# A change to a kernel

A Trainium2 kernel in raw Bass. Each change is traced through the code before it is run; then its result is given, and at the end why.

## The inputs

From the reference program:

~~~python
kernel_name = 'mk_adaln_ffn_d2_seqx_r8_55b6e7'
~~~

The reference program's inputs, by name, type and shape:

~~~text
x: float32 [128, 32, 512]
itok_B_2_6: int32 [128]
itok_B_4_50: int32 [128]
L0_cond_W_gate: float32 [1376, 512]
L0_cond_W_up: float32 [1376, 512]
L0_cond_W_down: float32 [512, 1376]
L0_cond_A_gate: float32 [1, 16, 16, 512]
L0_cond_B_gate: float32 [1, 16, 1376, 16]
L0_cond_A_up: float32 [1, 16, 16, 512]
L0_cond_B_up: float32 [1, 16, 1376, 16]
L0_cond_A_down: float32 [1, 16, 16, 1376]
L0_cond_B_down: float32 [1, 16, 512, 16]
L0_ffn_weight: float32 [512, 512]
L0_ffn_bias: float32 [512]
L1_cond_A: float32 [64, 512, 16]
L1_cond_B: float32 [64, 16, 512]
L1_ffn_lora_A: float32 [8, 16, 512]
L1_ffn_lora_B: float32 [8, 512, 16]
L1_ffn_W: float32 [512, 512]
L1_ffn_bias: float32 [512]
L1_ffn_lora_weights: float32 [8]
~~~

## The kernel

This version passes the check below. Parts that the changes do not touch are left out, as marked.

~~~python
from contextlib import ExitStack
import numpy as np
import concourse.bass as bass
from concourse import mybir
BATCH, SEQ, H = 128, 32, 512
F = 1376
RANK = 16
R0, R1 = 16, 64
N_LORA = 8
P = 128
TOKENS = BATCH * SEQ
G = TOKENS // P
GB = P // SEQ
KC = H // P
CHUNKS = [(1024, 352), (0, 512), (512, 512)]
BLOCKS = [(f, min(P, F - f)) for f in range(0, F, P)]
NBLK = len(BLOCKS)
CHUNK_BLOCKS = [range(8, 11), range(0, 4), range(4, 8)]
NC = len(CHUNKS)
T_AT = CHUNKS[0][1]
RING_LAG = [0, -1, 1]
ACT_SLOT = [0, 1, 0]
ACTT_SLOT = [0, 4, 0]
AW = KC * 2 * RANK
ADW = NBLK * RANK
GR = GB * RANK
GW = F + 2 * GR
GU_BANK = [(0, 1), (2, 0), (1, 2)]
MW = H + GR
MH = MW // 2
# ... lines 31 to 33 left out
ROWS_RING = 3
f32 = mybir.dt.float32
f32r = mybir.dt.float32r
i32 = mybir.dt.int32
ALU = mybir.AluOpType
ACT = mybir.ActivationFunctionType
def constants():
    p = np.arange(P)
    ident = np.eye(P, dtype=np.float32)
    own = (p[:, None] // SEQ == np.arange(GR)[None, :] // RANK) * np.float32(LORA0_SCALE)
    own_tok = np.concatenate([own, own], axis=1).astype(np.float32)
    own_row = (p[:, None] // (2 * RANK) == p[None, :] // SEQ).astype(np.float32)
    idx = np.zeros((P, 11), np.float32)
    for b in range(GB):
        idx[:, b] = RANK * ((p % GR) // RANK == b)
        idx[:, 5 + b] = RANK * (p // (2 * RANK) == b)
    idx[:, 4] = idx[:, 9] = p % RANK
    idx[:, 10] = p
    return np.concatenate([ident, own_tok, own_row, idx], axis=1).astype(np.float32)
CONST_W = 3 * P + 11
def build_adaln_ffn(nc, xT, x, wgu, signT, wd, bd, btab, atab, la, lbT, lw, w1T, a1, b1tab,
                    bias0, bias1, id0, id1, consts, sb_table, c_table, out):
    ctx = ExitStack()
    with ctx:
        base = (nc.sbuf_base + 31) // 32 * 32
        cursor = [base]
        def place(name, shape, dtype, at=None):
            n = 4 * int(np.prod(shape[1:]))
            n = (n + 31) // 32 * 32
            if at is None:
                at = cursor
            t = nc.alloc_sbuf_tensor_at(name, shape, dtype, offset=at[0])
            at[0] += n
            return t
# ... lines 68 to 71 left out
        down_at = [cursor[0]]
        down_sb = place("down_sb", [P, NBLK, 2, MW], f32r)
        down_end = cursor[0]
        xT_raw = place("xT_raw", [P, KC, P], f32)
        xT_sb = place("xT_sb", [P, KC, 2, P], f32r)
        a_raw = place("a_raw", [P, GB, AW + ADW], f32)
        t_own = place("t_own", [P, 2, 2, GR], f32)
        tT_sb = place("tT_sb", [P, 2, 2, P], f32r)
        loop_at = [cursor[0]]
        b_raw = place("b_raw", [P, 1024], f32)
        b_sb = [place(f"b_sb{c}", [P, 2 * w], f32r) for c, (_, w) in enumerate(CHUNKS)]
        b_end = cursor[0]
        x_sb = place("x_sb", [P, H], f32)
        x1T_sb = place("x1T_sb", [P, KC, 2, P], f32r)
        act_sb = place("act_sb", [P, 2, 512], f32)
        actT_sb = place("actT_sb", [P, 8, 2, P], f32r)
        td_own = place("td_own", [P, 2, GR], f32)
# ... lines 89 to 94 left out
        c_sb = place("c_sb", [P, 2, H], f32r)
        b1_raw = place("b1_raw", [P, GB, KC * RANK], f32)
        b1_sb = place("b1_sb", [P, KC, GB, 2, RANK], f32r)
        loop_end = cursor[0]
        bias_sb = place("bias_sb", [P, 2, H], f32)
        const_sb = place("const_sb", [P, CONST_W], f32)
        idx_rows = place("idx_rows", [P, 2, G], i32)
        idx_feat = place("idx_feat", [P, 2, BATCH], i32)
        now = place("now", [P, 2 * GB + 4], i32)
        now_a, now_b1 = now[:, 0:GB], now[:, GB:2 * GB]
        now_b, now_sb, now_c, zero = (now[:, 2 * GB + n:2 * GB + n + 1] for n in range(4))
        assert cursor[0] <= nc.sbuf_usable_end, (cursor[0], nc.sbuf_usable_end)
        ident = const_sb[:, 0:P]
        own_tok = const_sb[:, P:2 * P]
        own_row = const_sb[:, 2 * P:3 * P]
        idx_c = const_sb[:, 3 * P:CONST_W]
        wg_a = wg_sb[:, :, :, F:GW].rearrange("p h k (b r) -> p h b k r", b=GB)
        down_a = down_sb[:, :, :, H:MW].rearrange("p n h (b r) -> p h b n r", b=GB)
        def in_place(name, shape, at):
            whole = nc.alloc_sbuf_tensor_at(name + "_raw", shape, f32, offset=at[0])
            return whole, place(name + "_lo", shape, f32r, at)
# ... lines 116 to 139 left out
        wd_hi = nc.alloc_sbuf_tensor_at("wd_hi", [P, KC, F], f32r, offset=wu_at)
        def bank(name):
            return ctx.enter_context(nc.psum_tensor(name, [P, 512], f32))
        gu_ps = [bank("gu0_ps"), bank("gu1_ps"), bank("gu2_ps")]
        y_ps = [bank("y0_ps"), bank("y1_ps")]
        actT_ps, x1T_ps, mix_ps = bank("actT_ps"), bank("x1T_ps"), bank("mix_ps")
        t1_ps, tdT_ps, tT_ps = mix_ps[:, 0:2 * P], mix_ps[:, 0:P], mix_ps[:, 2 * P:4 * P]
        out_ps = x1T_ps
        ring_ps = [y_ps[0], y_ps[1], actT_ps, x1T_ps]
        def sem(name):
            return ctx.enter_context(nc.semaphore(name))
        names = ("const_in", "bias_in", "id_in", "sign_in", "bd_in", "la_in", "lb_in", "w1_in",
                 "sign_done", "wd_hi", "wd_lo", "bd_hi", "bd_lo", "la_hi", "la_lo", "lb_scaled", "lb_hi", "lb_lo",
                 "ids_done", "dve_step", "down_mm", "down_hi", "down_lo", "sbd_mm", "sbd_out", "weff_mm", "weff_sum",
                 "weff_hi", "weff_lo", "a1_hi", "a1_lo", "c_mm", "c_out", "w_hi", "w_lo", "silu_ready")
        S = {n: sem("pro_" + n) for n in names}
# ... lines 156 to 158 left out
        wu_in = [sem(f"pro_wu_in{k}") for k in range(KC)]
        rows_free = [sem(f"pro_rows_free{k}") for k in range(ROWS_RING)]
        names = ("xT_in", "xT_hi", "xT_lo", "x_in", "x_biased", "gate_mm", "up_mm", "silu_done", "act_done",
                 "act_tr", "actT_hi", "actT_lo", "down_mm", "a_in", "a_hi", "a_lo", "ad_hi", "ad_lo", "t_mm",
                 "t_masked", "t_tr", "tT_hi", "tT_lo", "td_masked", "td_tr", "tdT_hi", "tdT_lo", "y_mm", "x1_done",
                 "x1_tr", "x1T_hi", "x1T_lo", "x1_biased", "b1_in", "b1_hi", "b1_lo", "t1_mm", "t1_added", "t1_masked",
                 "t1_hi", "t1_lo", "c_in", "c_hi", "c_lo", "out_mm", "out_done", "stored", "b_in", "b_hi", "b_lo",
                 "sbd_in", "sbd_hi", "sbd_lo", "idx", "idx_a")
        L = {n: sem(n) for n in names}
        block = ctx.enter_context(nc.Block())
        def after(engine, semaphore, count):
            if not isinstance(count, int) or count > 0:
                engine.wait_ge(semaphore, count)
        def hi(t):
            return t.bitcast(f32)
        def rows_stored(engine):
            for k in range(ROWS_RING):
                engine.wait_ge(rows_free[k], 16 * len(range(k, 10, ROWS_RING)))
        @block.sync
        def _(sp):
# ... lines 179 to 203 left out
            def load_xT(g):
                after(sp, L["xT_lo"], g)
                sp.dma_start(xT_raw[:], xT[bass.ds(g * P, P), :].rearrange("p (k t) -> p k t", k=KC)
                             ).then_inc(L["xT_in"], 16)
            def load_x(g):
                after(sp, L["stored"], 16 * g)
                sp.dma_start(x_sb[:], x[bass.ds(g * P, P), :]).then_inc(L["x_in"], 16)
            def store(g):
                sp.wait_ge(L["out_done"], g + 1)
                sp.dma_start(out[bass.ds(g * P, P), :], x_sb[:]).then_inc(L["stored"], 16)
            load_xT(1)
            sp.wait_ge(S["down_mm"], NBLK)
# ... lines 216 to 223 left out
            store(G - 1)
            sp.wait_ge(L["stored"], 16 * G)
        @block.gpsimd
        def _(pool):
            pool.dma_start(const_sb[:], consts).then_inc(S["const_in"], 16)
            pool.dma_start(id_raw[:, 0, :], id0.to_broadcast([P, BATCH])).then_inc(S["id_in"], 16)
            pool.dma_start(id_raw[:, 1, :], id1.to_broadcast([P, BATCH])).then_inc(S["id_in"], 16)
            nc.gpsimd.memset(zero, 0).then_inc(S["ids_done"], 1)
            pool.wait_ge(S["ids_done"], 5)
            def gather(dst, index, table, signal):
                nc.gpsimd.indirect_dma_start(
                    out=dst, out_offset=None, in_=table,
                    in_offset=bass.IndirectOffsetOnAxis(ap=index, axis=0)).then_inc(signal, 16)
            def gather_a(g):
                after(pool, L["ad_lo"], g)
                nc.gpsimd.tensor_copy(now_a, idx_feat[:, 0, bass.ds(g * GB, GB)]).then_inc(L["idx_a"], 1)
                pool.wait_ge(L["idx_a"], 1)
                pool.sem_clear(L["idx_a"])
                for b in range(GB):
                    gather(a_raw[:, b, :], now_a[:, b:b + 1], atab, L["a_in"])
            def indices(g, prev, nxt):
                n = 0
                if nxt is not None:
                    after(pool, L["b_lo"], nxt * NC)
                    nc.gpsimd.tensor_copy(now_b, idx_rows[:, 0, bass.ds(nxt, 1)]).then_inc(L["idx"], 1)
                    n += 1
                if g is not None:
                    after(pool, L["sbd_lo"], g)
                    nc.gpsimd.tensor_copy(now_sb, idx_rows[:, 0, bass.ds(g, 1)]).then_inc(L["idx"], 1)
                    after(pool, L["b1_lo"], g)
                    nc.gpsimd.tensor_copy(now_b1, idx_feat[:, 1, bass.ds(g * GB, GB)]).then_inc(L["idx"], 1)
                    n += 2
                if prev is not None:
                    after(pool, L["out_mm"], prev)
                    nc.gpsimd.tensor_copy(now_c, idx_rows[:, 1, bass.ds(prev, 1)]).then_inc(L["idx"], 1)
                    n += 1
                pool.wait_ge(L["idx"], n)
                pool.sem_clear(L["idx"])
            def gather_b(g, c):
                if c > 0:
                    pool.wait_ge(L["b_lo"], g * NC + c)
                    nc.gpsimd.tensor_tensor(now_b, now_b, zero, ALU.add).then_inc(L["idx"], 1)
                    pool.wait_ge(L["idx"], 1)
                    pool.sem_clear(L["idx"])
                gather(b_raw[:, 0:2 * CHUNKS[c][1]], now_b, btab[c], L["b_in"])
            def add_bias0(g):
                pool.wait_ge(L["x_in"], 16 * g + 16)
                nc.gpsimd.tensor_tensor(x_sb[:], x_sb[:], bias_sb[:, 0, :], ALU.add).then_inc(L["x_biased"], 1)
            def add_bias1(g):
                pool.wait_ge(L["x1_tr"], g + 1)
                nc.gpsimd.tensor_tensor(x_sb[:], x_sb[:], bias_sb[:, 1, :], ALU.add).then_inc(L["x1_biased"], 1)
            def step(g, prev, nxt):
                indices(g, prev, nxt)
# ... lines 277 to 291 left out
                    add_bias1(prev)
                if nxt is not None:
                    gather_b(nxt, 2)
            gather_a(0)
            pool.dma_start(bias_sb[:, 0, :], bias0.to_broadcast([P, H])).then_inc(S["bias_in"], 16)
            pool.dma_start(bias_sb[:, 1, :], bias1.to_broadcast([P, H])).then_inc(S["bias_in"], 16)
            nc.gpsimd.tensor_copy(now_b, idx_rows[:, 0, 0:1]).then_inc(L["idx"], 1)
            pool.wait_ge(L["idx"], 1)
            pool.sem_clear(L["idx"])
            pool.wait_ge(S["sbd_mm"], 2)
            for c in range(NC):
                gather_b(0, c)
            pool.wait_ge(S["down_mm"], NBLK)
            rows_stored(pool)
            pool.wait_ge(S["bias_in"], 32)
            step(0, None, 1)
            with pool.Fori(1, G - 1) as g:
# ... lines 309 to 312 left out
        def _(act):
            def copy(o, i):
                return nc.scalar.copy(o, i)
            def split_xT(g):
                act.wait_ge(L["xT_in"], 16 * g + 16)
                after(act, L["up_mm"], g * NC)
                copy(xT_sb[:, :, 0, :], xT_raw[:]).then_inc(L["xT_hi"], 1)
            def split_a(g):
                act.wait_ge(L["a_in"], 16 * GB * g + 16 * GB)
                after(act, L["t_mm"], g)
                copy(wg_a[:, 0], a_raw[:, :, 0:AW].rearrange("p b (k r) -> p b k r", k=KC)).then_inc(L["a_hi"], 1)
            def split_ad(g):
                act.wait_ge(L["a_in"], 16 * GB * g + 16 * GB)
                after(act, L["down_mm"], g * NC)
                copy(down_a[:, 0], a_raw[:, :, AW:].rearrange("p b (n r) -> p b n r", n=NBLK)).then_inc(L["ad_hi"], 1)
            def split_b(g, c):
                act.wait_ge(L["b_in"], 16 * (g * NC + c) + 16)
                after(act, L["up_mm"], (g - 1) * NC + c + 1)
                copy(b_sb[c][:], b_raw[:, 0:2 * CHUNKS[c][1]]).then_inc(L["b_hi"], 1)
            def split_sbd(g):
                act.wait_ge(L["sbd_in"], 16 * g + 16)
                after(act, L["y_mm"], g)
                copy(sbd_sb[:], row_raw[:]).then_inc(L["sbd_hi"], 1)
            def split_b1(g):
                act.wait_ge(L["b1_in"], 16 * GB * g + 16 * GB)
                after(act, L["t1_mm"], g)
                copy(b1_sb[:, :, :, 0, :].rearrange("p k b r -> p b k r"),
                     b1_raw[:].rearrange("p b (k r) -> p b k r", k=KC)).then_inc(L["b1_hi"], 1)
            def split_c(g):
                act.wait_ge(L["c_in"], 16 * g + 16)
                copy(c_sb[:, 0, :], c_raw[:]).then_inc(L["c_hi"], 1)
            def silu(g, c):
                w = CHUNKS[c][1]
                act.wait_ge(L["gate_mm"], g * NC + c + 1)
                after(act, L["act_tr"], g * NC + RING_LAG[c])
                nc.scalar.activation(act_sb[:, ACT_SLOT[c], 0:w], gu_ps[GU_BANK[c][0]][:, 0:w], ACT.Silu
                                     ).then_inc(L["silu_done"], 1)
            def split_actT(g, c):
                n = len(CHUNK_BLOCKS[c])
                act.wait_ge(L["act_tr"], g * NC + c + 1)
                after(act, L["down_mm"], g * NC + RING_LAG[c])
                copy(actT_sb[:, ACTT_SLOT[c]:ACTT_SLOT[c] + n, 0, :],
                     actT_ps[:, 0:n * P].rearrange("p (n t) -> p n t", n=n)).then_inc(L["actT_hi"], 1)
            def split_t(g):
                act.wait_ge(L["t_tr"], g + 1)
                after(act, L["up_mm"], g * NC)
                copy(tT_sb[:, 0, :, :], tT_ps.rearrange("p (u t) -> p u t", u=2)).then_inc(L["tT_hi"], 1)
            def split_td(g):
                act.wait_ge(L["td_tr"], g + 1)
                after(act, L["y_mm"], g)
                copy(tdT_sb[:, 0, :], tdT_ps).then_inc(L["tdT_hi"], 1)
            def split_x1(g):
                act.wait_ge(L["x1_tr"], g + 1)
                after(act, L["t1_mm"], g)
                copy(x1T_sb[:, :, 0, :], x1T_ps[:].rearrange("p (k t) -> p k t", k=KC)).then_inc(L["x1T_hi"], 1)
            def split_up(c):
                f, w = CHUNKS[c]
                for k in range(KC):
                    act.wait_ge(wu_in[k], 16)
                    copy(wu_sb[:, 0, k, f:f + w], wu_raw[:, k, f:f + w]).then_inc(S["w_hi"], 1)
            def split_t1(g):
                act.wait_ge(L["t1_masked"], g + 1)
                after(act, L["out_mm"], g)
                copy(t1_sb[:, 0, :], t1_sum[:]).then_inc(L["t1_hi"], 1)
            def step(g, prev, nxt):
                if g is not None:
# ... lines 379 to 411 left out
            def split_a1(n):
                act.wait_ge(a1_in[n // 4], 16)
                after(act, S["c_mm"], n - A1_RING + 1)
                copy(a1_hi[:, n % A1_RING, :, :], a1_raw[:, n, :, :]).then_inc(S["a1_hi"], 1)
            def split_wd(k):
                act.wait_ge(wd_in[k], 16)
                copy(wd_hi[:, k, :], wd_raw[:, k, :]).then_inc(S["wd_hi"], 1)
            def rows_slot(n):
                after(act, rows_free[n % ROWS_RING], 16 * (n // ROWS_RING))
                return rows_out[:, n % ROWS_RING, :]
# ... lines 422 to 444 left out
            for n, (_, m) in enumerate(BLOCKS):
                act.wait_ge(S["down_mm"], n + 1)
                copy(down_sb[0:m, n, 0, 0:H], ring_ps[(KC + 10 + n) % 4][0:m, :]).then_inc(S["down_hi"], 1)
                if n < KC:
                    act.wait_ge(wg_in[n], 16)
                    copy(wg_sb[:, 0, n, 0:F], wg_raw[:, n, 0:F]).then_inc(S["w_hi"], 1)
                if n == 4:
                    split_xT(0)
# ... lines 453 to 455 left out
                if n == 7:
                    act.wait_ge(S["const_in"], 16)
                    nc.scalar.activation(mix_ps[:, 0:1], ident[:, 0:1], ACT.Silu).then_inc(S["silu_ready"], 1)
            split_up(0)
            rows_stored(act)
# ... lines 461 to 470 left out
        def _(dve):
            def lo(o, whole, high):
                return nc.vector.tensor_tensor(o, whole, hi(high), ALU.subtract)
            steps = [0]
            def link(instruction):
                steps[0] += 1
                instruction.then_inc(S["dve_step"], 1)
                dve.wait_ge(S["dve_step"], steps[0])
            def split_xT(g):
                dve.wait_ge(L["xT_hi"], g + 1)
                lo(xT_sb[:, :, 1, :], xT_raw[:], xT_sb[:, :, 0, :]).then_inc(L["xT_lo"], 1)
            def split_a(g):
                dve.wait_ge(L["a_hi"], g + 1)
                lo(wg_a[:, 1], a_raw[:, :, 0:AW].rearrange("p b (k r) -> p b k r", k=KC), wg_a[:, 0]
                   ).then_inc(L["a_lo"], 1)
            def split_ad(g):
                dve.wait_ge(L["ad_hi"], g + 1)
                lo(down_a[:, 1], a_raw[:, :, AW:].rearrange("p b (n r) -> p b n r", n=NBLK), down_a[:, 0]
                   ).then_inc(L["ad_lo"], 1)
            def split_b(g, c):
                dve.wait_ge(L["b_hi"], g * NC + c + 1)
                lo(b_sb[c][GR:, :], b_raw[GR:, 0:2 * CHUNKS[c][1]], b_sb[c][GR:, :]).then_inc(L["b_lo"], 1)
            def split_sbd(g):
                dve.wait_ge(L["sbd_hi"], g + 1)
                lo(sbd_sb[GR:, :], row_raw[GR:, :], sbd_sb[GR:, :]).then_inc(L["sbd_lo"], 1)
            def split_b1(g):
                dve.wait_ge(L["b1_hi"], g + 1)
                lo(b1_sb[:, :, :, 1, :].rearrange("p k b r -> p b k r"),
                   b1_raw[:].rearrange("p b (k r) -> p b k r", k=KC),
                   b1_sb[:, :, :, 0, :].rearrange("p k b r -> p b k r")).then_inc(L["b1_lo"], 1)
            def split_c(g):
                dve.wait_ge(L["c_hi"], g + 1)
                lo(c_sb[:, 1, :], c_raw[:], c_sb[:, 0, :]).then_inc(L["c_lo"], 1)
            def gated(g, c):
                w = CHUNKS[c][1]
                dve.wait_ge(L["up_mm"], g * NC + c + 1)
                dve.wait_ge(L["silu_done"], g * NC + c + 1)
                a = act_sb[:, ACT_SLOT[c], 0:w]
                nc.vector.tensor_tensor(a, a, gu_ps[GU_BANK[c][1]][:, 0:w], ALU.mult).then_inc(L["act_done"], 1)
            def split_actT(g, c):
                n, at = len(CHUNK_BLOCKS[c]), ACTT_SLOT[c]
                dve.wait_ge(L["actT_hi"], g * NC + c + 1)
                lo(actT_sb[:, at:at + n, 1, :], actT_ps[:, 0:n * P].rearrange("p (n t) -> p n t", n=n),
                   actT_sb[:, at:at + n, 0, :]).then_inc(L["actT_lo"], 1)
            def own_t(g):
                dve.wait_ge(L["t_mm"], g + 1)
                after(dve, L["t_tr"], g)
                t = gu_ps[0][:, T_AT:T_AT + 2 * GR].rearrange("p (b u r) -> p u b r", b=GB, u=2)
                for d in range(2):
                    last = nc.vector.tensor_tensor(t_own[:, :, d, :].rearrange("p u (b r) -> p u b r", b=GB), t,
                                                   own_tok.rearrange("p (u b r) -> p u b r", u=2, b=GB), ALU.mult)
                last.then_inc(L["t_masked"], 1)
            def split_t(g):
                dve.wait_ge(L["tT_hi"], g + 1)
                lo(tT_sb[:, 1, :, :], tT_ps.rearrange("p (u t) -> p u t", u=2), tT_sb[:, 0, :, :]
                   ).then_inc(L["tT_lo"], 1)
            def own_td(g):
                dve.wait_ge(L["down_mm"], g * NC + NC)
                after(dve, L["td_tr"], g)
                for d in range(2):
                    last = nc.vector.tensor_tensor(td_own[:, d, :], y_ps[1][:, H - MH:MH], own_tok[:, 0:GR], ALU.mult)
                last.then_inc(L["td_masked"], 1)
            def split_td(g):
                dve.wait_ge(L["tdT_hi"], g + 1)
                lo(tdT_sb[:, 1, :], tdT_ps, tdT_sb[:, 0, :]).then_inc(L["tdT_lo"], 1)
            def add_y(g):
                dve.wait_ge(L["y_mm"], g + 1)
                dve.wait_ge(L["x_biased"], g + 1)
                nc.vector.tensor_tensor(x_sb[:, 0:MH], x_sb[:, 0:MH], y_ps[0][:, 0:MH], ALU.add)
                nc.vector.tensor_tensor(x_sb[:, MH:H], x_sb[:, MH:H], y_ps[1][:, 0:H - MH],
                                        ALU.add).then_inc(L["x1_done"], 1)
            def split_x1(g):
                dve.wait_ge(L["x1T_hi"], g + 1)
                lo(x1T_sb[:, :, 1, :], x1T_ps[:].rearrange("p (k t) -> p k t", k=KC), x1T_sb[:, :, 0, :]
                   ).then_inc(L["x1T_lo"], 1)
            def split_up(c):
                f, w = CHUNKS[c]
                for k in range(KC):
                    dve.wait_ge(S["w_hi"], KC + c * KC + k + 1)
                    lo(wu_sb[:, 1, k, f:f + w], wu_raw[:, k, f:f + w], wu_sb[:, 0, k, f:f + w]
                       ).then_inc(S["w_lo"], 1)
            def own_t1(g):
                dve.wait_ge(L["t1_mm"], g + 1)
                nc.vector.tensor_copy(t1_sum[:], t1_ps[:, 0:P]).then_inc(L["t1_added"], 1)
                dve.wait_ge(L["t1_added"], 2 * g + 1)
                nc.vector.tensor_tensor(t1_sum[:], t1_sum[:], t1_ps[:, P:2 * P], ALU.add).then_inc(L["t1_added"], 1)
                dve.wait_ge(L["t1_added"], 2 * g + 2)
                nc.vector.tensor_tensor(t1_sum[:], t1_sum[:], own_row, ALU.mult).then_inc(L["t1_masked"], 1)
            def split_t1(g):
                dve.wait_ge(L["t1_hi"], g + 1)
                lo(t1_sb[:, 1, :], t1_sum[:], t1_sb[:, 0, :]).then_inc(L["t1_lo"], 1)
            def add_out(g):
                dve.wait_ge(L["out_mm"], g + 1)
                dve.wait_ge(L["x1_biased"], g + 1)
                nc.vector.tensor_tensor(x_sb[:], x_sb[:], out_ps[:], ALU.add).then_inc(L["out_done"], 1)
            def step(g, prev, nxt):
                if g is not None:
# ... lines 568 to 609 left out
            link(nc.vector.tensor_scalar(lw_sb[:, 1:2], lw_sb[:, 0:1], LORA1_SCALE, None, ALU.mult))
            nc.vector.tensor_scalar(lb_raw[:], lb_raw[:], lw_sb[:, 1:2], None, ALU.mult).then_inc(S["lb_scaled"], 1)
            dve.wait_ge(S["la_hi"], 1)
            lo(la_lo[:], la_raw[:], la_hi[:]).then_inc(S["la_lo"], 1)
            dve.wait_ge(S["lb_hi"], 1)
            lo(lb_lo[:], lb_raw[:], lb_hi[:]).then_inc(S["lb_lo"], 1)
            def split_a1(n):
                dve.wait_ge(S["a1_hi"], n + 1)
                lo(a1_lo[:, n, :, :], a1_raw[:, n, :, :], a1_hi[:, n % A1_RING, :, :]).then_inc(S["a1_lo"], 1)
            dve.wait_ge(S["w1_in"], 16)
            for k in range(KC + 1):
# ... lines 621 to 624 left out
                if k > 0:
                    dve.wait_ge(S["weff_hi"], k)
                    lo(weff_lo[:, k - 1, :], weff_raw[:, k - 1, :], weff_hi[:, k - 1, :]).then_inc(S["weff_lo"], 1)
                if k == KC - 1:
                    split_a1(0)
# ... lines 630 to 633 left out
            for n, count in enumerate((R0, R1)):
                link(nc.vector.tensor_scalar(id_f[:, n, :], id_raw[:, n, :], float(count - 1), 0.0, ALU.min, ALU.max))
                nc.vector.tensor_scalar(idx_feat[:, n, :], id_f[:, n, :], float(P), idx_c[:, 10:11],
                                        ALU.mult, ALU.add).then_inc(S["ids_done"], 1)
                own = id_f[:, n, :].rearrange("p (g b) -> p b g", b=GB)
                link(nc.vector.tensor_scalar(id_acc[:, n, :], own[:, 0, :], idx_c[:, 5 * n:5 * n + 1],
                                             idx_c[:, 5 * n + 4:5 * n + 5], ALU.mult, ALU.add))
                for b in range(1, GB):
                    to = idx_rows if b == GB - 1 else id_acc
                    last = nc.vector.scalar_tensor_tensor(to[:, n, :], own[:, b, :], idx_c[:, 5 * n + b:5 * n + b + 1],
                                                          id_acc[:, n, :], ALU.mult, ALU.add)
                    if b < GB - 1:
                        link(last)
                last.then_inc(S["ids_done"], 1)
            for n in range(A1_RING, 8):
                split_a1(n)
            dve.wait_ge(S["bd_hi"], 1)
            lo(bd_lo[:], bd_raw[:], bd_hi[:]).then_inc(S["bd_lo"], 1)
            for k in range(KC):
                dve.wait_ge(S["wd_hi"], k + 1)
                lo(wd_lo[:, k, :], wd_raw[:, k, :], wd_hi[:, k, :]).then_inc(S["wd_lo"], 1)
            for n, (_, m) in enumerate(BLOCKS):
                dve.wait_ge(S["down_hi"], n + 1)
                lo(down_sb[0:m, n, 1, 0:H], ring_ps[(KC + 10 + n) % 4][0:m, :], down_sb[0:m, n, 0, 0:H]
                   ).then_inc(S["down_lo"], 1)
                if n < KC:
                    dve.wait_ge(S["w_hi"], n + 1)
                    lo(wg_sb[:, 1, n, 0:F], wg_raw[:, n, 0:F], wg_sb[:, 0, n, 0:F]).then_inc(S["w_lo"], 1)
                if n == 4:
                    split_xT(0)
# ... lines 664 to 677 left out
        def _(pe):
            def product(o, terms, signal, start=True, stop=True, check=True):
                for n, (w, m) in enumerate(terms):
                    last = nc.tensor.matmul(o, w, m, start=start and n == 0, stop=stop and n == len(terms) - 1,
                                            skip_group_check=not check)
                return last.then_inc(signal, 1) if signal is not None else last
            THREE = ((0, 0), (0, 1), (1, 0))
            def first(g):
                return isinstance(g, int) and g == 0
            def gate(g, c):
                f, w = CHUNKS[c]
                if c == 0:
                    pe.wait_ge(L["xT_lo"], g + 1)
                    pe.wait_ge(L["a_lo"], g + 1)
                    if first(g):
                        pe.wait_ge(S["w_lo"], KC)
                    after(pe, L["act_done"], g * NC - 1)
                    w += 2 * GR
                elif c == 1:
                    after(pe, L["act_done"], g * NC)
                else:
                    pe.wait_ge(L["act_done"], g * NC + 1)
                last = product(gu_ps[GU_BANK[c][0]][:, 0:w], [(xT_sb[:, k, a, :], wg_sb[:, b, k, f:f + w])
                                                             for k in range(KC) for a, b in THREE], None)
                if c == 0:
                    last.then_inc(L["t_mm"], 1)
            def up(g, c):
                f, w = CHUNKS[c]
                if first(g):
                    pe.wait_ge(S["w_lo"], KC + (c + 1) * KC)
                after(pe, L["silu_done"], g * NC + c)
                product(gu_ps[GU_BANK[c][1]][:, 0:w], [(xT_sb[:, k, a, :], wu_sb[:, b, k, f:f + w])
                                                       for k in range(KC) for a, b in THREE], None)
            def lora(g, c, u):
                w = CHUNKS[c][1]
                if c == 0 and u == 0:
                    pe.wait_ge(L["tT_lo"], g + 1)
                if u == 0:
                    pe.wait_ge(L["b_lo"], g * NC + c + 1)
                product(gu_ps[GU_BANK[c][u]][:, 0:w], [(tT_sb[:, a, u, :], b_sb[c][:, u * w:(u + 1) * w])
                                                       for a in range(2)],
                        L[("gate_mm", "up_mm")[u]], start=False, check=False)
            def t_transpose(g):
                if first(g):
                    pe.wait_ge(S["silu_ready"], 1)
                pe.wait_ge(L["t_masked"], g + 1)
                after(pe, L["tT_lo"], g)
                for u in range(2):
                    last = nc.tensor.transpose(tT_ps[:, u * P:(u + 1) * P],
                                               t_own[:, u, :, :].rearrange("p d r -> p (d r)"), ident)
                last.then_inc(L["t_tr"], 1)
            def act_transpose(g, c):
                pe.wait_ge(L["act_done"], g * NC + c + 1)
                after(pe, L["actT_lo"], g * NC + c)
                if first(g) and c == 0:
                    pe.wait_ge(S["down_lo"], NBLK)
                for n, blk in enumerate(CHUNK_BLOCKS[c]):
                    m = BLOCKS[blk][1]
                    last = nc.tensor.transpose(actT_ps[0:m, n * P:(n + 1) * P],
                                               act_sb[:, ACT_SLOT[c], n * P:n * P + m], ident)
                last.then_inc(L["act_tr"], 1)
            def down(g, c):
                pe.wait_ge(L["actT_lo"], g * NC + c + 1)
                if c == 0:
                    pe.wait_ge(L["ad_lo"], g + 1)
                    after(pe, L["x1_done"], g)
                for n, blk in enumerate(CHUNK_BLOCKS[c]):
                    m = BLOCKS[blk][1]
                    for a, b in THREE:
                        for half in range(2):
                            last = nc.tensor.matmul(
                                y_ps[half][:, 0:MH], actT_sb[0:m, ACTT_SLOT[c] + n, a, :],
                                down_sb[0:m, blk, b, half * MH:(half + 1) * MH],
                                start=c == 0 and n == 0 and (a, b) == (0, 0),
                                stop=c == NC - 1 and n == len(CHUNK_BLOCKS[c]) - 1 and (a, b) == (1, 0))
                last.then_inc(L["down_mm"], 1)
            def td_transpose(g):
                pe.wait_ge(L["td_masked"], g + 1)
                after(pe, L["t1_added"], 2 * g)
                nc.tensor.transpose(tdT_ps, td_own[:].rearrange("p d r -> p (d r)"), ident).then_inc(L["td_tr"], 1)
            def down_lora(g):
                pe.wait_ge(L["tdT_lo"], g + 1)
                pe.wait_ge(L["sbd_lo"], g + 1)
                for a in range(2):
                    for half, (c0, c1) in enumerate(((0, MH), (MH, H))):
                        last = nc.tensor.matmul(y_ps[half][:, 0:c1 - c0], tdT_sb[:, a, :], sbd_sb[:, c0:c1],
                                                start=False, stop=a == 1, skip_group_check=True)
                last.then_inc(L["y_mm"], 1)
            def x1_transpose(g):
                pe.wait_ge(L["x1_done"], g + 1)
                after(pe, L["out_done"], g)
                for k in range(KC):
                    last = nc.tensor.transpose(x1T_ps[:, k * P:(k + 1) * P], x_sb[:, k * P:(k + 1) * P], ident)
                last.then_inc(L["x1_tr"], 1)
            def t1_product(g):
                pe.wait_ge(L["x1T_lo"], g + 1)
                pe.wait_ge(L["b1_lo"], g + 1)
                product(t1_ps, [(b1_sb[:, k, :, :, :].rearrange("p b h r -> p (b h r)"),
                                 x1T_sb[:, k, :, :].rearrange("p h t -> p (h t)"))
                                for k in range(KC)], L["t1_mm"])
            def out_product(g):
                pe.wait_ge(L["t1_lo"], g + 1)
                pe.wait_ge(L["c_lo"], g + 1)
                product(out_ps[:], [(t1_sb[:, a, :], c_sb[:, b, :]) for a, b in THREE], L["out_mm"])
            def step(g, prev, nxt):
                if g is not None:
                    gate(g, 0)
                    up(g, 0)
                    t_transpose(g)
                if prev is not None:
                    down(prev, 2)
                if g is not None:
                    lora(g, 0, 0)
                    lora(g, 0, 1)
                    gate(g, 1)
                    lora(g, 1, 0)
                if prev is not None:
                    td_transpose(prev)
                if g is not None:
                    act_transpose(g, 0)
                    up(g, 1)
                    lora(g, 1, 1)
                if prev is not None:
                    down_lora(prev)
                if g is not None:
                    gate(g, 2)
                    lora(g, 2, 0)
                    act_transpose(g, 1)
                if prev is not None:
                    x1_transpose(prev)
                if g is not None:
                    down(g, 0)
                    up(g, 2)
                    lora(g, 2, 1)
                if prev is not None:
                    t1_product(prev)
                if g is not None:
                    down(g, 1)
                    act_transpose(g, 2)
                if prev is not None:
# ... lines 818 to 855 left out
def kernel(**inputs):
# ... lines 857 to 861 left out
    gate_b = v["L0_cond_B_gate"][0].transpose(0, 2, 1).reshape(R0 * RANK, F)
    up_b = v["L0_cond_B_up"][0].transpose(0, 2, 1).reshape(R0 * RANK, F)
# ... lines 864 to 868 left out
    arrays = {
        "xT": x.reshape(G, P, KC, P).transpose(0, 3, 2, 1).reshape(G * P, H),
        "x": x,
        "wgu": np.stack([feat(v["L0_cond_W_gate"].T), feat(v["L0_cond_W_up"].T)], axis=1).reshape(P, 2 * KC, F),
        "signT": feat(v["L0_ffn_weight"].T),
        "wd": feat(v["L0_cond_W_down"]),
        "bd": feat(v["L0_cond_B_down"][0].transpose(1, 0, 2).reshape(H, R0 * RANK)),
        **{f"btab{c}": np.concatenate([gate_b[:, f:f + w], up_b[:, f:f + w]], axis=1)
           for c, (f, w) in enumerate(CHUNKS)},
        "atab": np.concatenate([a_rows, ad_rows], axis=1),
        "la": v["L1_ffn_lora_A"].reshape(N_LORA * RANK, H),
        "lbT": v["L1_ffn_lora_B"].transpose(0, 2, 1).reshape(N_LORA * RANK, H),
        "lw": np.repeat(v["L1_ffn_lora_weights"], RANK).reshape(P, 1),
        "w1T": feat(v["L1_ffn_W"].T),
# ... lines 883 to 892 left out
    args = {n: nc.dram_tensor(f"in_{n}", a.shape, mybir.dt.from_np(a.dtype), kind="ExternalInput").ap()
            for n, a in arrays.items()}
    args["btab"] = [args.pop(f"btab{c}") for c in range(NC)]
    args["sb_table"] = nc.dram_tensor("sb_table", (R0 * RANK, H), f32, kind="Internal").ap()
    args["c_table"] = nc.dram_tensor("c_table", (R1 * RANK, H), f32, kind="Internal").ap()
    args["out"] = nc.dram_tensor("out_x", (TOKENS, H), f32, kind="ExternalOutput").ap()
# ... lines 899 to 902 left out
~~~

## The check

Each version is built for the chip and then run in the instruction-level simulator with its race detector on. The run must end, and the outputs must be finite and agree with the reference within bounds. A version can fail by a data race, a semaphore race, a deadlock, NaN or inf, wrong values, a read of memory that it has not written, or a refusal by the build. The simulator fills memory that was never written with NaN and refuses most reads of bytes that still belong to an earlier tile.

## Change 1, to the kernel above

~~~diff
--- before.py
+++ after.py
@@ -21,6 +21,7 @@
 RING_LAG = [0, -1, 1]
 ACT_SLOT = [0, 1, 0]
 ACTT_SLOT = [0, 4, 0]
+B_SLOT = [0, 1, 0]
 AW = KC * 2 * RANK
 ADW = NBLK * RANK
 GR = GB * RANK
@@ -43,14 +44,15 @@
     own = (p[:, None] // SEQ == np.arange(GR)[None, :] // RANK) * np.float32(LORA0_SCALE)
     own_tok = np.concatenate([own, own], axis=1).astype(np.float32)
     own_row = (p[:, None] // (2 * RANK) == p[None, :] // SEQ).astype(np.float32)
-    idx = np.zeros((P, 11), np.float32)
+    idx = np.zeros((P, 12), np.float32)
     for b in range(GB):
         idx[:, b] = RANK * ((p % GR) // RANK == b)
         idx[:, 5 + b] = RANK * (p // (2 * RANK) == b)
     idx[:, 4] = idx[:, 9] = p % RANK
     idx[:, 10] = p
+    idx[:, 11] = R0 * RANK * (p // GR)
     return np.concatenate([ident, own_tok, own_row, idx], axis=1).astype(np.float32)
-CONST_W = 3 * P + 11
+CONST_W = 3 * P + 12
 def build_adaln_ffn(nc, xT, x, wgu, signT, wd, bd, btab, atab, la, lbT, lw, w1T, a1, b1tab,
                     bias0, bias1, id0, id1, consts, sb_table, c_table, out):
     ctx = ExitStack()
@@ -75,11 +77,11 @@
         xT_raw = place("xT_raw", [P, KC, P], f32)
         xT_sb = place("xT_sb", [P, KC, 2, P], f32r)
         a_raw = place("a_raw", [P, GB, AW + ADW], f32)
-        t_own = place("t_own", [P, 2, 2, GR], f32)
-        tT_sb = place("tT_sb", [P, 2, 2, P], f32r)
+        t_own = place("t_own", [P, 2, GR], f32)
+        tT_sb = place("tT_sb", [P, 2, P], f32r)
         loop_at = [cursor[0]]
-        b_raw = place("b_raw", [P, 1024], f32)
-        b_sb = [place(f"b_sb{c}", [P, 2 * w], f32r) for c, (_, w) in enumerate(CHUNKS)]
+        b_raw = place("b_raw", [P, 2, 512], f32)
+        b_sb = [place(f"b_sb{c}", [P, 2, w], f32r) for c, (_, w) in enumerate(CHUNKS)]
         b_end = cursor[0]
         x_sb = place("x_sb", [P, H], f32)
         x1T_sb = place("x1T_sb", [P, KC, 2, P], f32r)
@@ -98,7 +100,7 @@
         loop_end = cursor[0]
         bias_sb = place("bias_sb", [P, 2, H], f32)
         const_sb = place("const_sb", [P, CONST_W], f32)
-        idx_rows = place("idx_rows", [P, 2, G], i32)
+        idx_rows = place("idx_rows", [P, 3, G], i32)
         idx_feat = place("idx_feat", [P, 2, BATCH], i32)
         now = place("now", [P, 2 * GB + 4], i32)
         now_a, now_b1 = now[:, 0:GB], now[:, GB:2 * GB]
@@ -143,7 +145,7 @@
         gu_ps = [bank("gu0_ps"), bank("gu1_ps"), bank("gu2_ps")]
         y_ps = [bank("y0_ps"), bank("y1_ps")]
         actT_ps, x1T_ps, mix_ps = bank("actT_ps"), bank("x1T_ps"), bank("mix_ps")
-        t1_ps, tdT_ps, tT_ps = mix_ps[:, 0:2 * P], mix_ps[:, 0:P], mix_ps[:, 2 * P:4 * P]
+        t1_ps, tdT_ps, tT_ps = mix_ps[:, 0:2 * P], mix_ps[:, 0:P], mix_ps[:, 2 * P:3 * P]
         out_ps = x1T_ps
         ring_ps = [y_ps[0], y_ps[1], actT_ps, x1T_ps]
         def sem(name):
@@ -162,7 +164,7 @@
                  "act_tr", "actT_hi", "actT_lo", "down_mm", "a_in", "a_hi", "a_lo", "ad_hi", "ad_lo", "t_mm",
                  "t_masked", "t_tr", "tT_hi", "tT_lo", "td_masked", "td_tr", "tdT_hi", "tdT_lo", "y_mm", "x1_done",
                  "x1_tr", "x1T_hi", "x1T_lo", "x1_biased", "b1_in", "b1_hi", "b1_lo", "t1_mm", "t1_added", "t1_masked",
-                 "t1_hi", "t1_lo", "c_in", "c_hi", "c_lo", "out_mm", "out_done", "stored", "b_in", "b_hi", "b_lo",
+                 "t1_hi", "t1_lo", "c_in", "c_hi", "c_lo", "out_mm", "out_done", "stored", "b_in0", "b_in1", "b_hi", "b_lo",
                  "sbd_in", "sbd_hi", "sbd_lo", "idx", "idx_a")
         L = {n: sem(n) for n in names}
         block = ctx.enter_context(nc.Block())
@@ -229,7 +231,7 @@
             pool.dma_start(id_raw[:, 0, :], id0.to_broadcast([P, BATCH])).then_inc(S["id_in"], 16)
             pool.dma_start(id_raw[:, 1, :], id1.to_broadcast([P, BATCH])).then_inc(S["id_in"], 16)
             nc.gpsimd.memset(zero, 0).then_inc(S["ids_done"], 1)
-            pool.wait_ge(S["ids_done"], 5)
+            pool.wait_ge(S["ids_done"], 6)
             def gather(dst, index, table, signal):
                 nc.gpsimd.indirect_dma_start(
                     out=dst, out_offset=None, in_=table,
@@ -245,7 +247,7 @@
                 n = 0
                 if nxt is not None:
                     after(pool, L["b_lo"], nxt * NC)
-                    nc.gpsimd.tensor_copy(now_b, idx_rows[:, 0, bass.ds(nxt, 1)]).then_inc(L["idx"], 1)
+                    nc.gpsimd.tensor_copy(now_b, idx_rows[:, 2, bass.ds(nxt, 1)]).then_inc(L["idx"], 1)
                     n += 1
                 if g is not None:
                     after(pool, L["sbd_lo"], g)
@@ -260,12 +262,12 @@
                 pool.wait_ge(L["idx"], n)
                 pool.sem_clear(L["idx"])
             def gather_b(g, c):
-                if c > 0:
-                    pool.wait_ge(L["b_lo"], g * NC + c)
+                if c == 2:
+                    pool.wait_ge(L["b_lo"], g * NC + 1)
                     nc.gpsimd.tensor_tensor(now_b, now_b, zero, ALU.add).then_inc(L["idx"], 1)
                     pool.wait_ge(L["idx"], 1)
                     pool.sem_clear(L["idx"])
-                gather(b_raw[:, 0:2 * CHUNKS[c][1]], now_b, btab[c], L["b_in"])
+                gather(b_raw[:, B_SLOT[c], 0:CHUNKS[c][1]], now_b, btab[c], L[f"b_in{B_SLOT[c]}"])
             def add_bias0(g):
                 pool.wait_ge(L["x_in"], 16 * g + 16)
                 nc.gpsimd.tensor_tensor(x_sb[:], x_sb[:], bias_sb[:, 0, :], ALU.add).then_inc(L["x_biased"], 1)
@@ -295,7 +297,7 @@
             gather_a(0)
             pool.dma_start(bias_sb[:, 0, :], bias0.to_broadcast([P, H])).then_inc(S["bias_in"], 16)
             pool.dma_start(bias_sb[:, 1, :], bias1.to_broadcast([P, H])).then_inc(S["bias_in"], 16)
-            nc.gpsimd.tensor_copy(now_b, idx_rows[:, 0, 0:1]).then_inc(L["idx"], 1)
+            nc.gpsimd.tensor_copy(now_b, idx_rows[:, 2, 0:1]).then_inc(L["idx"], 1)
             pool.wait_ge(L["idx"], 1)
             pool.sem_clear(L["idx"])
             pool.wait_ge(S["sbd_mm"], 2)
@@ -326,9 +328,12 @@
                 after(act, L["down_mm"], g * NC)
                 copy(down_a[:, 0], a_raw[:, :, AW:].rearrange("p b (n r) -> p b n r", n=NBLK)).then_inc(L["ad_hi"], 1)
             def split_b(g, c):
-                act.wait_ge(L["b_in"], 16 * (g * NC + c) + 16)
+                if c == 1:
+                    act.wait_ge(L["b_in1"], 16 * g + 16)
+                else:
+                    act.wait_ge(L["b_in0"], 32 * g + (16 if c == 0 else 32))
                 after(act, L["up_mm"], (g - 1) * NC + c + 1)
-                copy(b_sb[c][:], b_raw[:, 0:2 * CHUNKS[c][1]]).then_inc(L["b_hi"], 1)
+                copy(b_sb[c][:, 0, :], b_raw[:, B_SLOT[c], 0:CHUNKS[c][1]]).then_inc(L["b_hi"], 1)
             def split_sbd(g):
                 act.wait_ge(L["sbd_in"], 16 * g + 16)
                 after(act, L["y_mm"], g)
@@ -356,7 +361,7 @@
             def split_t(g):
                 act.wait_ge(L["t_tr"], g + 1)
                 after(act, L["up_mm"], g * NC)
-                copy(tT_sb[:, 0, :, :], tT_ps.rearrange("p (u t) -> p u t", u=2)).then_inc(L["tT_hi"], 1)
+                copy(tT_sb[:, 0, :], tT_ps).then_inc(L["tT_hi"], 1)
             def split_td(g):
                 act.wait_ge(L["td_tr"], g + 1)
                 after(act, L["y_mm"], g)
@@ -489,7 +494,7 @@
                    ).then_inc(L["ad_lo"], 1)
             def split_b(g, c):
                 dve.wait_ge(L["b_hi"], g * NC + c + 1)
-                lo(b_sb[c][GR:, :], b_raw[GR:, 0:2 * CHUNKS[c][1]], b_sb[c][GR:, :]).then_inc(L["b_lo"], 1)
+                lo(b_sb[c][:, 1, :], b_raw[:, B_SLOT[c], 0:CHUNKS[c][1]], b_sb[c][:, 0, :]).then_inc(L["b_lo"], 1)
             def split_sbd(g):
                 dve.wait_ge(L["sbd_hi"], g + 1)
                 lo(sbd_sb[GR:, :], row_raw[GR:, :], sbd_sb[GR:, :]).then_inc(L["sbd_lo"], 1)
@@ -516,14 +521,12 @@
                 dve.wait_ge(L["t_mm"], g + 1)
                 after(dve, L["t_tr"], g)
                 t = gu_ps[0][:, T_AT:T_AT + 2 * GR].rearrange("p (b u r) -> p u b r", b=GB, u=2)
-                for d in range(2):
-                    last = nc.vector.tensor_tensor(t_own[:, :, d, :].rearrange("p u (b r) -> p u b r", b=GB), t,
-                                                   own_tok.rearrange("p (u b r) -> p u b r", u=2, b=GB), ALU.mult)
-                last.then_inc(L["t_masked"], 1)
+                nc.vector.tensor_tensor(t_own[:].rearrange("p u (b r) -> p u b r", b=GB), t,
+                                        own_tok.rearrange("p (u b r) -> p u b r", u=2, b=GB), ALU.mult
+                                        ).then_inc(L["t_masked"], 1)
             def split_t(g):
                 dve.wait_ge(L["tT_hi"], g + 1)
-                lo(tT_sb[:, 1, :, :], tT_ps.rearrange("p (u t) -> p u t", u=2), tT_sb[:, 0, :, :]
-                   ).then_inc(L["tT_lo"], 1)
+                lo(tT_sb[:, 1, :], tT_ps, tT_sb[:, 0, :]).then_inc(L["tT_lo"], 1)
             def own_td(g):
                 dve.wait_ge(L["down_mm"], g * NC + NC)
                 after(dve, L["td_tr"], g)
@@ -645,6 +648,9 @@
                     if b < GB - 1:
                         link(last)
                 last.then_inc(S["ids_done"], 1)
+            dve.wait_ge(S["ids_done"], 5)
+            nc.vector.tensor_scalar(idx_rows[:, 2, :], idx_rows[:, 0, :], 1.0, idx_c[:, 11:12], ALU.mult, ALU.add
+                                    ).then_inc(S["ids_done"], 1)
             for n in range(A1_RING, 8):
                 split_a1(n)
             dve.wait_ge(S["bd_hi"], 1)
@@ -708,24 +714,24 @@
                 after(pe, L["silu_done"], g * NC + c)
                 product(gu_ps[GU_BANK[c][1]][:, 0:w], [(xT_sb[:, k, a, :], wu_sb[:, b, k, f:f + w])
                                                        for k in range(KC) for a, b in THREE], None)
-            def lora(g, c, u):
+            def lora(g, c):
                 w = CHUNKS[c][1]
-                if c == 0 and u == 0:
+                if c == 0:
                     pe.wait_ge(L["tT_lo"], g + 1)
-                if u == 0:
-                    pe.wait_ge(L["b_lo"], g * NC + c + 1)
-                product(gu_ps[GU_BANK[c][u]][:, 0:w], [(tT_sb[:, a, u, :], b_sb[c][:, u * w:(u + 1) * w])
-                                                       for a in range(2)],
-                        L[("gate_mm", "up_mm")[u]], start=False, check=False)
+                pe.wait_ge(L["b_lo"], g * NC + c + 1)
+                for n, (a, b) in enumerate(THREE):
+                    for u, done in ((0, "gate_mm"), (1, "up_mm")):
+                        rows = slice(u * GR, (u + 1) * GR)
+                        last = nc.tensor.matmul(gu_ps[GU_BANK[c][u]][:, 0:w], tT_sb[rows, a, :], b_sb[c][rows, b, :],
+                                                start=False, stop=n == 2, skip_group_check=True)
+                        if n == 2:
+                            last.then_inc(L[done], 1)
             def t_transpose(g):
                 if first(g):
                     pe.wait_ge(S["silu_ready"], 1)
                 pe.wait_ge(L["t_masked"], g + 1)
                 after(pe, L["tT_lo"], g)
-                for u in range(2):
-                    last = nc.tensor.transpose(tT_ps[:, u * P:(u + 1) * P],
-                                               t_own[:, u, :, :].rearrange("p d r -> p (d r)"), ident)
-                last.then_inc(L["t_tr"], 1)
+                nc.tensor.transpose(tT_ps, t_own[:].rearrange("p u r -> p (u r)"), ident).then_inc(L["t_tr"], 1)
             def act_transpose(g, c):
                 pe.wait_ge(L["act_done"], g * NC + c + 1)
                 after(pe, L["actT_lo"], g * NC + c)
@@ -787,28 +793,25 @@
                 if prev is not None:
                     down(prev, 2)
                 if g is not None:
-                    lora(g, 0, 0)
-                    lora(g, 0, 1)
+                    lora(g, 0)
                     gate(g, 1)
-                    lora(g, 1, 0)
                 if prev is not None:
                     td_transpose(prev)
                 if g is not None:
                     act_transpose(g, 0)
                     up(g, 1)
-                    lora(g, 1, 1)
+                    lora(g, 1)
                 if prev is not None:
                     down_lora(prev)
                 if g is not None:
                     gate(g, 2)
-                    lora(g, 2, 0)
                     act_transpose(g, 1)
                 if prev is not None:
                     x1_transpose(prev)
                 if g is not None:
                     down(g, 0)
                     up(g, 2)
-                    lora(g, 2, 1)
+                    lora(g, 2)
                 if prev is not None:
                     t1_product(prev)
                 if g is not None:
@@ -873,7 +876,7 @@
         "signT": feat(v["L0_ffn_weight"].T),
         "wd": feat(v["L0_cond_W_down"]),
         "bd": feat(v["L0_cond_B_down"][0].transpose(1, 0, 2).reshape(H, R0 * RANK)),
-        **{f"btab{c}": np.concatenate([gate_b[:, f:f + w], up_b[:, f:f + w]], axis=1)
+        **{f"btab{c}": np.concatenate([gate_b[:, f:f + w], up_b[:, f:f + w]], axis=0)
            for c, (f, w) in enumerate(CHUNKS)},
         "atab": np.concatenate([a_rows, ad_rows], axis=1),
         "la": v["L1_ffn_lora_A"].reshape(N_LORA * RANK, H),
~~~

### Trace

1. The diff, in order.
- `B_SLOT = [0, 1, 0]`; a twelfth index column, 256*(p//64); `CONST_W` 396.
- `t_own` becomes [P,2,64], `tT_sb` [P,2,128]; `b_raw` [P,2,512]; `b_sb[c]` [P,2,w]; `idx_rows` gets a third row.
- `tT_ps` is `mix_ps[:, 256:384]`.
- `b_in` becomes `b_in0` and `b_in1`.
- Pool waits for `ids_done` 6; `now_b` comes from row 2; `gather_b` waits and rewrites `now_b` only for c == 2.
- ACT and DVE: `split_b`, `split_t` and `own_t` take the new shapes.
- DVE waits for `ids_done` 5 and computes `idx_rows[:, 2, :]`.
- PE: `lora(g, c)` does both halves with K = 64 and three terms; one transpose; both halves run after `up`.
- Host: `btab` is stacked on axis 0.

2. Space. `t_own` falls from 1024 to 512 bytes, `tT_sb` from 2048 to 1024. `b_raw` stays at 4096, and the `b_sb` sizes are unchanged. `const_sb` goes from 1580 to 1584 bytes, both padded to 1600; `idx_rows` grows by 128. The total shrinks.

3. Are the row indices right? Row 0 holds, for partition p, 16*id[b] + p%16 with b = (p%64)//16, the same for p and p+64. Row 2 adds 256 for p ≥ 64. `btab[c]` has 256 gate rows and then 256 up rows, so the largest index is 511 of 512. Gate rows land on partitions 0-63, up rows on 64-127.

4. Is row 2 written safely? `ids_done` receives 1 from the memset and 2 per pass of n, making 5. DVE waits for 5, so the last `idx_rows[:, 0, :]` write has completed; then the sixth increment comes. Pool's memset precedes its own wait for 6, so no cycle arises. The fp32 arithmetic on values up to 511 is exact, and the scalar operand is a [P,1] fp32 column, as for `idx_feat`.

5. Do `t` and `b` match? `own_t` writes u, b, r in order, so the transpose gives row 64u + 16b + r. That is partition p of the gathered rows. `THREE` covers hi*hi, hi*lo and lo*hi. `split_b` writes b_sb[:,0] on ACT and b_sb[:,1] on DVE, over all 128 partitions, before `b_lo`. The values agree.

6. Are the K = 64 matmuls legal? Both operands start at partition 0 or at 64. The Trainium skill's TensorE page allows row tiles at 0/32/64/96. Its PSUM page warns that different row tiles must not write one bank at once: u = 0 always writes the gate bank and u = 1 the up bank, (0,1), (2,0), (1,2), which differ for every c. `start=False` adds on bits set by the `gate` and `up` products, whose columns cover 0:w.

7. Does the later `lora` disturb a bank? Bank 0: `up(g,1)` waits for silu_done 3g+1, and `t_transpose` has already waited for `t_masked`. Bank 2: `gate(g,1)` stays unread until `lora(g,1)` signals `gate_mm`; `up(g,2)` waits for silu_done 3g+2. Bank 1: `gate(g,2)` waits for act_done 3g+1, then holds until `lora(g,2)`. No start falls between a product and its own `lora` in that bank.

8. Can the later `gate_mm` deadlock? For c = 1 it now follows `td_transpose(prev)` and `act_transpose(g,0)`, which need act_done 3g+1 and earlier counts. For c = 2 it now follows `act_transpose(g,1)` and `down(g,0)`, both of which need actT_lo 3g+1. ACT must therefore run `split_actT(g,0)` before `silu(g,2)`. The order in ACT's step is left out. `act_transpose(g,0)` stood before `gate(g,2)` already, so that order is the natural one, but it stays unconfirmed.

9. Buffer reuse. `tT_sb` is rewritten after up_mm 3g, the last `lora` of g-1. `b_sb[c]` is rewritten after up_mm 3(g-1)+c+1, signalled by the final matmul of `lora(g-1,c)`. Both hold, since MATMULs complete in order.

10. Gather semaphores. `b_in0` gets 16 for c = 0 and 16 for c = 2; the waits are 32g+16 and 32g+32. Gather 2 issues only after b_lo 3g+1, so its increments cannot fill the first wait. `b_in1` is waited for at 16g+16 with one gather per g. Trips g = 0, 15 and 31 give waits 16/32, 496/512 and 1008/1024 on `b_in0`.

11. `b_raw` bytes. Slot 0 bytes 0-1407 for c = 0; c = 2 then writes 0-2047 after b_lo 3g+1, when both readers of chunk 0 are done. Slot 1, bytes 2048-4095, is rewritten after `indices` has waited for b_lo 3*nxt. In the prologue, bytes 2816-4095 are now first written with no `b_lo` wait, straight after sbd_mm 2. The overlay placements are left out, so this cannot be tested.

12. `now_b`: who still reads it when it is rewritten? Before, c = 1 waited for b_lo 3g+1 and c = 2 for 3g+2, so every earlier gather had landed before `tensor_tensor(now_b, now_b, zero, ALU.add)`. In the prologue, gather 0 and gather 1 now issue back to back, both with index `now_b`. Then c = 2 executes `pool.wait_ge(L["b_lo"], g * NC + 1)`, which is 1 at g = 0. `b_lo` = 1 follows `b_hi` = 1 and `b_in0` = 16, thus only gather 0. Gather 1 signals `b_in1`, which Pool never waits for at this point. The rewrite writes all 128 entries of `now_b`.

13. Does Pool's program order close it? The GPSIMD page of the Trainium skill says consecutive Pool instructions are no barrier between Q7 cores, and that descriptor generation is done by a pair of cores. A core outside that pair may write its partitions of `now_b` while gather 1's indices are still being read. The wait on gather 0 proves nothing about gather 1, since DMAs finish independently. The same pair recurs each step: `indices` renews `now_b`, gathers 0 and 1 issue, and c = 2 waits for 3*nxt+1. The rewrite stores equal values, so the numbers would not show it; the access pair is unordered all the same. Whether the detector holds an index read open until the gather completes is not shown.

14. Weighing. Index arithmetic, shapes, banks and counts hold. Two placements are unseen: ACT's order for chunk 2 and the prologue overlay. The printed fault is the write of `now_b` against the index read of gather 1, met first in the prologue. The forecast is a data race report there; a pass remains possible if the index is counted as read at issue.

Verdict before the run: it fails with a data race (chance of passing: 44 in 100).

### Result

The version failed with a data race.

~~~text
RaceCondition: Single-core race (core 0)
WRITE(now_78) without proper synchronization with prior op READ(now_78) that updates b_in1 to 16, but this WRITE only waited on b_in1 >= 0.
Prior Instruction I-235 :  PL DMACopy out=[dt.float32@b_raw_57_set+512:[[1024, 128], [1, 512]]] in=[dt.float32@in_btab1_set:[[512, 512], [1, 512]], dt.int32@now_78_set+8:[[12, 128], [1, 1]], R[Pool_last_index_233]] queue=qPoolDynamic mode=Copy oob_is_err=True cce_op=AluOpType.bypass single_packet=False ant_dge_precooked=False  update:S[b_in1]+=16
Current Instruction I-237 :  PL TensorTensor wait:S[b_lo]>=1 out=[dt.int32@now_78_set+8:[[12, 128], [1, 1]]] in=[dt.int32@now_78_set+8:[[12, 128], [1, 1]], dt.int32@now_78_set+11:[[12, 128], [1, 1]]] op=AluOpType.add  update:S[idx]++1
~~~

## Trying a fix

Step 12 found it. I-235 is prologue gather 1, reading `now_b` (`now_78_set+8`) and updating `b_in1` to 16; I-237 is the rewrite, waiting only for `b_lo` >= 1. Pool needs gather 1's own count, `b_in1` 16*g+16, before rewriting.

~~~diff
--- before.py
+++ after.py
@@ -265,4 +265,5 @@
                 if c == 2:
                     pool.wait_ge(L["b_lo"], g * NC + 1)
+                    pool.wait_ge(L["b_in1"], 16 * g + 16)
                     nc.gpsimd.tensor_tensor(now_b, now_b, zero, ALU.add).then_inc(L["idx"], 1)
                     pool.wait_ge(L["idx"], 1)
~~~

Gather 1 is issued before this wait and needs nothing later from Pool, so the wait adds no cycle. `b_in1` gains 16 per group, which gives 16*g+16, the count ACT uses. `indices` already waits for all three chunks. The patch takes no space. Still unseen are the prologue overlay of slot 1 and ACT's order around chunk 2, where another race or a deadlock could have been hidden; a pass is more likely than not. Chance of passing: 72 in 100.

The patched version passed the check.

The run confirms that the wait for `b_in1` orders the rewrite after gather 1; the patched version was not run on a chip. It cures the fault and keeps the slots. Gather 2 no longer issues while gather 1 is in flight. For the loop steps, the try's claim that gather 1 is issued before this wait rests on left-out lines of Pool's step; the passing run bears it out. "Pool needs gather 1's own count" is too strict: `b_lo` at g*NC+2 implies the same landing, but also waits for both splits of chunk 1.

## Why change 1 failed

The deciding rule comes from the message: an index read stays open until the semaphore of its gather arrives. The Trainium skill's DMA page supports the other half: nothing orders DMAs across the 16 engines, so the landing of gather 0 proves nothing about gather 1. The passing kernel waited for `g * NC + c` in `b_lo` before each rewrite, which covered every earlier gather.

On a chip the rewrite adds zero in int32, exact by the skill's GPSIMD page, so it stores the values already there. The code thus points to no changed index: only the checker objects (not run).

The trace in hindsight. The forecast of a data race in the prologue was right, and step 12 decided it. The size, index and count figures of steps 2, 3, 4 and 10 recount correctly.

The result settles step 13's doubt: the detector does hold the index read open until completion. The recurrence in each loop step rested partly on left-out lines of Pool's step. Step 8 (ACT's order, called "the natural one" by guess) and step 11 (the prologue overlay of `b_raw`) also rested on unseen lines. The patched version leaves ACT's order and the overlay as they were and passed the simulator, which settles nothing about the chip.

To carry over. When a change splits a staging buffer into slots and relaxes the waits between gathers, check the index tile they share as well: each rewrite needs a wait or an explicit drain that implies completion of every gather still reading it, even if it stores equal values.
